# A change to a kernel

A Trainium2 kernel in raw Bass. Each change is traced through the code before it is run; then its result is given, and at the end why.

## The inputs

From the reference program:

~~~python
kernel_name = 'mk_early_fusion_embed_d1_tok_img768_r4_24fd2d'
~~~

The reference program's inputs, by name, type and shape:

~~~text
x: float32 [64, 3, 84, 84]
x_txt: int32 [64, 32]
L0_tok_w0: float32 [12, 3, 3, 3]
L0_tok_s0: float32 [12]
L0_tok_b0: float32 [12]
L0_tok_wdw: float32 [588, 1, 3, 3]
L0_tok_sdw: float32 [588]
L0_tok_bdw: float32 [588]
L0_tok_wpw: float32 [588, 12, 1, 1]
L0_tok_spw: float32 [588]
L0_tok_bpw: float32 [588]
L0_tok_w1: float32 [48, 12, 4, 4]
L0_tok_s1: float32 [48]
L0_tok_b1: float32 [48]
L0_tok_w2: float32 [48, 48, 2, 2]
L0_tok_s2: float32 [48]
L0_tok_b2: float32 [48]
L0_tok_w3: float32 [192, 48, 2, 2]
L0_tok_s3: float32 [192]
L0_tok_b3: float32 [192]
L0_txt_embedding: float32 [50257, 192]
L0_txt_pos_encoding: float32 [1, 512, 192]
L0_txt_ln_g: float32 [4, 192]
L0_txt_ln_b: float32 [4, 192]
L0_txt_in_w: float32 [4, 576, 192]
L0_txt_conv_w: float32 [4, 288, 1, 3]
L0_txt_dt_w: float32 [4, 288, 288]
L0_txt_dt_b: float32 [4, 288]
L0_txt_out_w: float32 [4, 192, 288]
L0_txt_layer_scale: float32 [4, 192]
L0_txt_final_g: float32 [192]
L0_txt_final_b: float32 [192]
L0_attn_W_qkv: float32 [192, 4608]
L0_attn_b_qkv: float32 [4608]
L0_attn_W_proj: float32 [1536, 192]
L0_attn_b_proj: float32 [192]
L0_ffn_Wr: float32 [8, 192]
L0_ffn_Wi: float32 [8, 768, 192]
L0_ffn_bi: float32 [8, 768]
L0_ffn_Wo: float32 [8, 192, 768]
L0_ffn_bo: float32 [8, 192]
~~~

## The kernel

This version passes the check below. Parts that the changes do not touch are left out, as marked.

~~~python
from contextlib import ExitStack
import concourse.bass as bass
from concourse import mybir
F32 = mybir.dt.float32
F32R = mybir.dt.float32r
BF16 = mybir.dt.bfloat16
I32 = mybir.dt.int32
U32 = mybir.dt.uint32
ALU = mybir.AluOpType
ACT = mybir.ActivationFunctionType
AX_X = mybir.AxisListType.X
BATCH = 64
D = 192
HALF = D // 2
TEXT_LEN = 32
IMG_LEN = 25
SEQ = IMG_LEN + TEXT_LEN
TOKENS = BATCH * SEQ
EPS = 1e-5
# ... lines 20 to 26 stand in the diff
    T = TEXT_LEN
    seqs_per_tile = 128 // T
    tiles = BATCH * T // 128
    TG = 4
# ... lines 31 to 37 stand in the diff
        def ps(name, shape):
            return ctx.enter_context(nc.psum_tensor("txt_ps_" + name, shape, F32))
        def sem(name):
            return ctx.enter_context(nc.semaphore("txt_" + name))
        idx = sb("idx", [128, tiles], I32)
        pos = sb("pos", [128, D])
        x = sb("x", [128, tiles, D])
# ... lines 45 to 75 stand in the diff
        gathered = [sem("gathered_%d" % g) for g in range(groups)]
        embedded = sem("embedded")
        consts_set = sem("consts_set")
        dt_bias_set = sem("dt_bias_set")
        in_w_loaded = sem("in_w_loaded")
        dt_w_loaded = sem("dt_w_loaded")
        out_raw_loaded = sem("out_raw_loaded")
        scale_halved = sem("scale_halved")
        out_w_ready = sem("out_w_ready")
        stats_done = sem("stats_done")
        var_ready = sem("var_ready")
        eps_added = sem("eps_added")
        rstd_ready = sem("rstd_ready")
        normed = sem("normed")
# ... lines 90 to 95 stand in the diff
        x2_sg_done = sem("x2_sg_done")
        ssm_ready = sem("ssm_ready")
        dt_done = sem("dt_done")
        dt_sg_done = sem("dt_sg_done")
        gate_done = sem("gate_done")
        xg_ready = sem("xg_ready")
# ... lines 102 to 106 left out
        def over_steps(eng, body):
            for g in range(groups):
                body(g, 0, g)
            with eng.Fori(1, LAYERS - 1) as layer:
                for g in range(groups):
# ... lines 112 to 117 stand in the diff
        @block.sync
        def _(sp):
            sp.dma_start(idx[:], io["txt_idx"]).then_inc(idx_loaded, 16)
            for dst, name in ((pos, "txt_pos"), (ident, "ident"), (final_g, "txt_final_g"), (final_b, "txt_final_b"),
                              (ln_gb, "txt_ln_gb"), (taps, "txt_taps"), (dt_b, "txt_dt_b")):
# ... lines 123 to 129 stand in the diff
                    sp.wait_ge(out_w_ready, layer)
# ... lines 131 to 137 stand in the diff
            with sp.Fori(1, LAYERS) as layer:
                load_layer(layer)
            rows = io["h"].rearrange("(n b t) d -> b t n d", b=seqs_per_tile, t=SEQ)
            for g in range(groups):
                sp.wait_ge(final_ready, g + 1)
                for b in range(seqs_per_tile):
                    sp.dma_start(rows[b, IMG_LEN:SEQ, g * TG:(g + 1) * TG, :],
                                 x[b * T:(b + 1) * T, g * TG:(g + 1) * TG, :]).then_inc(h_stored, 16)
            sp.wait_ge(h_stored, 16 * groups * seqs_per_tile)
        @block.gpsimd
        def _(pool):
            def gather(g):
                for t in range(g * TG, (g + 1) * TG):
                    pool.indirect_dma_start(
                        out=x[:, t, :], out_offset=None, in_=io["embedding"],
                        in_offset=bass.IndirectOffsetOnAxis(ap=idx[:, t:t + 1].bitcast(U32), axis=0),
                    ).then_inc(gathered[g], 16)
            pool.wait_ge(idx_loaded, 16)
            gather(0)
            pool.memset(minus_half[:], -0.5).then_inc(consts_set, 1)
            pool.wait_ge(consts_set, 1)
            pool.wait_ge(const_loaded, 16 * 7)
            pool.tensor_scalar(dt_bias[:], dt_b[:], -LN2, None, ALU.add).then_inc(dt_bias_set, 1)
            def inverse_deviation(n, par):
                pool.wait_ge(var_ready, n + 1)
                pool.sem_inc(wait_carrier, 1)
                pool.tensor_scalar(var_eps[:], mv[:, par, :, 1], EPS, None, ALU.add).then_inc(eps_added, 1)
                pool.wait_ge(eps_added, n + 1)
                pool.tensor_tensor(rstd[:, par, :], var_eps[:], minus_half[:], ALU.pow).then_inc(rstd_ready, 1)
# ... lines 167 to 177 stand in the diff
            gather(1)
            scale_out_weights(0)
            gather(2)
            gather(3)
            def step(i, layer, g):
                if not (isinstance(i, int) and i == steps - 1):
                    inverse_deviation(i + 1, (g + 1) % 2)
                if g == 1 and reached(layer, 1):
                    scale_out_weights(layer)
            over_steps(pool, step)
            for g in range(groups):
# ... lines 189 to 302 stand in the diff
                for t in range(TG):
                    s = dve.bn_stats(stats[:, t, :], x[:, g * TG + t, :])
                s.then_inc(stats_done, 1)
                dve.wait_ge(stats_done, n + 1)
                dve.sem_inc(wait_carrier, 1)
                for t in range(TG):
                    s = dve.bn_aggr(mv[:, par, t, :], stats[:, t, :])
                s.then_inc(var_ready, 1)
            def normalise(n, g, par):
                dve.wait_ge(rstd_ready, n + 1)
# ... lines 313 to 350 stand in the diff
                                  ALU.add).then_inc(added, 1)
            dve.wait_ge(const_loaded, 16 * 7)
            def embed(g):
                dve.wait_ge(gathered[g], 16 * TG)
# ... lines 355 to 360 stand in the diff
            def step(i, layer, g):
                more = not (isinstance(i, int) and i == steps - 1)
                if more:
                    if reached(i, 3):
                        dve.wait_ge(added, i - 2)
# ... lines 366 to 374 stand in the diff
                if reached(i, 1):
                    apply_gate(i - 1, (g - 1) % groups)
            def final_norm(g):
                dve.wait_ge(added, steps - groups + 1 + g)
                statistics(steps + g, g, g % 2)
                dve.wait_ge(rstd_ready, steps + g + 1)
                if g == 0:
                    dve.wait_ge(turned, 2 * steps)
                else:
                    dve.wait_ge(final_ready, g)
                for t in range(TG):
                    s = dve.scalar_tensor_tensor(xn[:, t, :], x[:, g * TG + t, :], mv[:, g % 2, t, 0:1], final_g[:],
                                                 ALU.subtract, ALU.mult)
                s.then_inc(scaled, 1)
                dve.wait_ge(scaled, g + 1)
                for t in range(TG):
                    s = dve.scalar_tensor_tensor(x[:, g * TG + t, :], xn[:, t, :], rstd[:, g % 2, t:t + 1], final_b[:],
                                                 ALU.mult, ALU.add)
# ... lines 393 to 403 left out
ROW = D + 2
SLOT = 128
# ... lines 406 to 408 left out
RING = 4
PAIR = 2 * SEQ
HEADS = 8
TILES = TOKENS // PAIR
SCALING = float(D) ** 0.5
def attention_stage(nc, io, slots, wait_carrier):
    GB = 4
    GT = GB * SEQ
    groups = BATCH // GB
# ... lines 418 to 424 left out
    PART = 4
    PARTS = ALL_BLOCKS // PART
    QK_PARTS = BLOCKS // PART
    PIECE = PART * 128
    PIECES = PARTS - QK_PARTS
    BIG, SMALL = 128, D - 128
    PIECES_AT = ((0,), (1, 2), (3,), (4, 5))
    with ExitStack() as ctx:
        def sb(name, shape, dt=F32):
            return ctx.enter_context(nc.sbuf_tensor("att_sb_" + name, shape, dt))
        def ps(name, shape):
            return ctx.enter_context(nc.psum_tensor("att_ps_" + name, shape, F32))
        def sem(name):
            return ctx.enter_context(nc.semaphore("att_" + name))
        ident = sb("ident", [128, 128])
# ... lines 440 to 448 left out
        mv = sb("mv", [PAIR, 2, 2])
        var_eps = sb("var_eps", [PAIR, 2])
        rstd = sb("rstd", [PAIR, 2])
# ... lines 452 to 455 left out
        xn = sb("xn", [PAIR, 2, 2 * BIG])
# ... lines 457 to 472 left out
        earlier = sb("earlier", [PAIR, 2, PAIR])
# ... lines 474 to 480 left out
        rows = sb("rows", [PAIR, RING, 2, ROW])
# ... lines 482 to 491 left out
        before = sb("before", [PAIR, 2, EXPERTS])
# ... lines 493 to 510 left out
        ring_ps = ps("ring_ps", [128, 2, 512])
# ... lines 512 to 514 left out
        out_ps = ps("out_ps", [BIG, 2, 512])
# ... lines 516 to 552 left out
        v_stored = [sem("v_stored_%d" % i) for i in range(PIECES)]
# ... lines 554 to 605 left out
        def _(sp):
            def store(group, par):
                sp.wait_ge(h1_ready, group * 2 + 2)
                sp.sem_inc(wait_carrier, 1)
                sp.dma_start(io["out"][bass.ds(group * GT, GT), :].rearrange("(t p) d -> p t d", p=PAIR), h1[:, par]
                             ).then_inc(h1_stored[par], 16)
            def load(group, par):
                if reached(group, 2):
                    sp.wait_ge(h_biased, group - 1)
                    sp.wait_ge(normed, group - 1)
                    sp.sem_inc(wait_carrier, 1)
                sp.dma_start(h_in[:, par], io["h"][bass.ds(group * GT, GT), :].rearrange("(t p) d -> p t d", p=PAIR)
                             ).then_inc(h_loaded[par], 16)
            def store_values(group, pieces):
                for piece in pieces:
                    t, part = divmod(piece, PIECES)
                    sp.wait_ge(v_read, group * 2 * PIECES + (piece + 1))
                    sp.sem_inc(wait_carrier, 1)
                    sp.dma_start(io["v"][bass.ds(group * GT + t * PAIR, PAIR), part * PIECE:(part + 1) * PIECE],
                                 v_tok[:, part, :]).then_inc(v_stored[part], 16)
            def load_values(group, j):
                b = group * GB + j
                for part in range(PIECES):
                    sp.wait_ge(v_stored[part], (group * 2 + (j // 2 + 1)) * 16)
                    sp.sem_inc(wait_carrier, 1)
# ... lines 631 to 685 left out
        def _(pool):
# ... lines 687 to 697 left out
            def add_bias(group, par, k):
# ... lines 699 to 702 left out
                for t in range(2):
                    last = pool.tensor_tensor(h1[:, par, t, :], h_in[:, par, t, :], proj_b[:], ALU.add)
# ... lines 705 to 761 left out
            def turn(group, par):
                pe.wait_ge(normed, group + 1)
                slot = ring_slot(group, par, 0)
                for h in range(2):
                    for t in range(2):
                        last = pe.transpose(slot[:, h * GT + t * PAIR:h * GT + (t + 1) * PAIR],
                                            xn[:, t, h * BIG:(h + 1) * BIG], ident[0:PAIR, 0:PAIR])
                last.then_inc(ring_done, 1)
# ... lines 770 to 1269 left out
REG = IMG // GRID
C0, C1, C2 = 3, 12, 48
SETS = 10
PER_SET = 5
UNITS = 4
UI = 8
IN_ROWS = PER_SET * C0 * 3
LANES = PER_SET * C1
XI = REG * (REG + 2)
PE_UNIT = UNITS - 1
ONES_ROW = (1.0, 16.0)
def image_stage(nc, io, wait_carrier):
# ... lines 1282 to 1284 left out
    RPX = REG * REG
    PIX = UI * RPX
    TAPS, SPOTS = 16, 9
# ... lines 1288 to 1290 left out
    RUN = BI * SPOTS
    P_DW, P_SDW, P_BDW, P_BPW, P_LEN = 0, 9, 10, 11, 12
# ... lines 1293 to 1297 left out
    STRIP = OUT_X * BATCH // 4
# ... lines 1299 to 1331 left out
    for use in (("conv1", LAST - 1, 0), ("conv1", LAST - 1, 1), ("conv2", LATE), ("conv1", LAST, 0), ("conv3", LATE),
                ("conv1", LAST, 1), ("conv2", LATE + 1), ("conv3", LATE + 1)):
        enter_ring(*use)
    with ExitStack() as ctx:
        def sb(name, shape, dt=F32):
            return ctx.enter_context(nc.sbuf_tensor("img_sb_" + name, shape, dt))
        def ps(name, shape):
            return ctx.enter_context(nc.psum_tensor("img_ps_" + name, shape, F32))
        def sem(name):
            return ctx.enter_context(nc.semaphore("img_" + name))
# ... lines 1342 to 1349 left out
        par = sb("par", [128, SETS, P_LEN])
# ... lines 1351 to 1357 left out
        taps = sb("taps", [128, 2, TAPS, RUN])
# ... lines 1359 to 1614 left out
        def _(act):
# ... lines 1616 to 1629 left out
            def take_depthwise(s, j):
# ... lines 1631 to 1634 left out
                act.activation(y1_pe[:, j].rearrange("p (b n) -> p b n", b=2), ring[:, k % 2, :, 0:2 * RPX], ACT.Gelu,
                               scale=par[:, s, P_SDW:P_SDW + 1], bias=par[:, s, P_BDW:P_BDW + 1]).then_inc(ring_emptied, 1)
            def make_taps(s, i):
# ... lines 1638 to 1641 left out
                for dy in range(4):
                    dst = taps[:, b, 4 * dy:4 * dy + 4, at:at + UI * SPOTS].rearrange("p d (b g v e) -> p b d g v e", b=4, v=3, e=3)
                    src = y2[:].rearrange("p b (d n) -> p b d n", d=4)[:, :, :, 0:2 * REG * 3].rearrange(
                        "p b d (g v w e) -> p w b d g v e", v=3, w=4, e=3)[:, dy]
                    last = act.activation(dst, src, ACT.Gelu, bias=par[:, s, P_BPW:P_BPW + 1])
                last.then_inc(taps_ready, 1)
            def take_conv1(s, b):
                k = ring_at["conv1", s, b]
                act.wait_ge(ring_filled, k + 1)
                for bank in range(2):
                    src = ring[:, k % 2, bank, 0:PER_SET * UI * SPOTS].rearrange("p (f y x) -> p f y x", y=3, x=3 * PER_SET)
                    at = b * BI + bank * UI
                    for ry in range(GRID):
# ... lines 1655 to 1660 left out
                        last = act.activation(dst, src[:, :, 0:ny, from_x:from_x + nx], ACT.Gelu,
                                              scale=sb1[:, 0:1], bias=sb1[:, 1:2])
                last.then_inc(ring_emptied, 1)
            def take_conv2(k):
                act.wait_ge(ring_filled, ring_at["conv2", k] + 1)
                for a in range(2):
                    src = ring[:, ring_at["conv2", k] % 2, a, 0:4 * STRIP].rearrange("p (d n e) -> p d n e", d=2, e=2)
                    dst = z2[:, :, a * STRIP:(a + 1) * STRIP].rearrange("p (d e) n -> p d n e", d=2)
                    last = act.activation(dst, src, ACT.Gelu, scale=sb2[:, 0:1], bias=sb2[:, 1:2])
# ... lines 1670 to 1723 left out
        def _(dve):
# ... lines 1725 to 1728 left out
            for s in range(SETS):
# ... lines 1730 to 1733 left out
                dve.tensor_scalar(total, window(s, *ORDER[0]), tap(s, *ORDER[0]), None, ALU.mult).then_inc(dw_tap, 1)
# ... lines 1735 to 1738 left out
def expert_stage(nc, io, slots, wait_carrier):
# ... lines 1740 to 1743 left out
    HB = FB // 2
    with ExitStack() as ctx:
        def sb(name, shape, dt=F32):
            return ctx.enter_context(nc.sbuf_tensor("moe_sb_" + name, shape, dt))
        def ps(name, shape):
            return ctx.enter_context(nc.psum_tensor("moe_ps_" + name, shape, F32))
        def sem(name):
            return ctx.enter_context(nc.semaphore("moe_" + name))
        ident = sb("ident", [128, 128])
# ... lines 1753 to 1767 left out
        turned = sem("turned")
# ... lines 1769 to 1785 left out
        def _(sp):
            sp.dma_start(ident[:], io["ident"]).then_inc(ident_loaded, 16)
            def load_rows(s, i):
                row = sp.value_load(slots[0:1, 0, bass.ds(s, 1)], min_val=0, max_val=SPARE)
                if reached(s, AHEAD):
                    sp.wait_ge(added, (s - (AHEAD - 1)) * 16)
                    sp.sem_inc(wait_carrier, 1)
# ... lines 1793 to 1797 left out
            def load_up(s, par):
                expert, changed = weights_of(s)
                if reached(s, 2):
                    sp.wait_ge(up_done, (s - 1) * 2)
                    sp.sem_inc(wait_carrier, 1)
                    sp.wait_ge(hidden_ready, (s - 1) * FB)
                    sp.sem_inc(wait_carrier, 1)
# ... lines 1805 to 1809 left out
            def load_down(s, par):
                expert, changed = weights_of(s)
                if reached(s, 2):
                    sp.wait_ge(bias_added, s - 1)
                    sp.sem_inc(wait_carrier, 1)
# ... lines 1815 to 1834 left out
        def _(pool):
            def add(s, i, k):
                pool.wait_ge(result_ready, s + 1)
                pool.sem_inc(wait_carrier, 1)
                if reached(s, 1):
                    pool.wait_ge(added, s * 16)
                    pool.sem_inc(wait_carrier, 1)
                pool.indirect_dma_start(io["out"], bass.IndirectOffsetOnAxis(x[:, i, D:D + 1].bitcast(U32), 0),
                                        result[:, i % 2, :], None, compute_op=ALU.add).then_inc(added, 16)
# ... lines 1844 to 1846 left out
        def _(pe):
            def turn(s, i, k):
                pe.wait_ge(rows_loaded[i], (k + 1) * 16)
                if reached(s, 2):
                    pe.wait_ge(xT_ready, s - 1)
                for h in range(2):
                    last = pe.transpose(turned_ps[:, i % 2, h * SLOT:(h + 1) * SLOT],
                                        x[:, i, h * HALF:(h + 1) * HALF], ident[:])
                last.then_inc(turned, 1)
            def up(s, i, k):
                pe.wait_ge(up_loaded[i % 2], use_of_pair(i, k) * 32)
                pe.wait_ge(xT_ready, s + 1)
                for b in range(2):
                    if reached(s, 2):
                        pe.wait_ge(hidden_ready, (s - 2) * FB + (b + 1) * HB)
                    for m in range(b * HB, (b + 1) * HB):
                        for h in range(2):
                            mm = pe.matmul(up_ps[:, (i % 2) * 2 + b, (m - b * HB) * SLOT:(m - b * HB + 1) * SLOT],
                                           up_w[:, i % 2, h, m * 128:(m + 1) * 128], xT[:, i % 2, h, :],
                                           start=(h == 0), stop=(h == 1))
                    mm.then_inc(up_done, 1)
            def down_of(s, i, k):
# ... lines 1869 to 1872 left out
                for m in range(FB):
                    mm = pe.matmul(down_ps[:, i % 2, 0:D], hidden[:, i % 2, m, :],
                                   down[:, i % 2, m * D:(m + 1) * D], start=(m == 0), stop=(m == FB - 1))
                mm.then_inc(down_done, 1)
# ... lines 1877 to 1897 left out
        def _(act):
            def gelu(s, i, k):
# ... lines 1900 to 1902 left out
                for m in range(FB):
                    if m % HB == 0:
                        act.wait_ge(up_done, s * 2 + (m // HB + 1))
                    act.activation(hidden[:, i % 2, m, :],
                                   up_ps[:, (i % 2) * 2 + m // HB, (m % HB) * SLOT:(m % HB + 1) * SLOT], ACT.Gelu,
                                   bias=up_b[:, i % 2, m:m + 1]).then_inc(hidden_ready, 1)
            over_slots(act, gelu)
        @block.vector
        def _(dve):
            def take_turned(s, i, k):
                dve.wait_ge(turned, s + 1)
# ... lines 1914 to 1917 left out
            def weigh(s, i, k):
# ... lines 1919 to 1922 left out
                dve.tensor_tensor(biased[:, i % 2], down_ps[:, i % 2, 0:D], down[:, i % 2, FB * D:(FB + 1) * D],
                                  ALU.add).then_inc(bias_added, 1)
# ... lines 1925 to 1955 left out
def _layouts(a):
    import numpy as np
    P = 128
    out = {}
    out["txt_idx"] = a["x_txt"].reshape(-1, P).T
    out["txt_pos"] = np.tile(a["L0_txt_pos_encoding"][0, :TEXT_LEN], (P // TEXT_LEN, 1))
    out["embedding"] = a["L0_txt_embedding"]
    out["ident"] = np.eye(P, dtype=np.float32)
# ... lines 1964 to 1976 stand in the diff
        tail = w[..., 128:].reshape(w.shape[0], 2, HEADS // 2, 1, 128)
        return np.concatenate([w[..., :128], tail], 3).reshape(w.shape[0], -1, 128)
    qkv_w, qkv_b = a["L0_attn_W_qkv"], a["L0_attn_b_qkv"]
    own = 2 * HEADS * D
    w = np.concatenate([blocks(qkv_w[:, :own]), qkv_w[:, own:].reshape(D, -1, 128)], 1)
    out["qkv_w"] = np.stack([w[:128], np.concatenate([w[128:], w[128:]])], 1)
    out["qk_b"] = blocks(qkv_b[None, :own])[0].T
    out["v_b"] = np.tile(qkv_b[own:].reshape(HEADS, D), (SEQ, 1)).reshape(-1, PAIR, D).transpose(1, 0, 2)
    pw = a["L0_attn_W_proj"].reshape(HEADS, D, D)
    out["proj_w"] = np.concatenate([pw[:, :128], pw[:, 128:].reshape(HEADS // 2, 128, D)]).transpose(1, 0, 2)
    out["proj_b"] = np.broadcast_to(a["L0_attn_b_proj"], (PAIR, D))
    first = np.tile(np.repeat([1.0, 0.0], SEQ), 4 * HEADS // 2)
    out["mask"] = np.stack([np.stack([first, 1 - first]), np.stack([1 - first, first]) * -1e30], 1).astype(np.float32)
    f = np.float32
    xp = np.pad(a["x"], ((0, 0), (0, 0), (1, 1), (1, 1)))
# ... lines 1992 to 2014 left out
    par = np.concatenate([by_region(a["L0_tok_wdw"]), by_region(a["L0_tok_sdw"]), by_region(a["L0_tok_bdw"]), by_region(a["L0_tok_bpw"])], 2)
# ... lines 2016 to 2019 left out
    for r in range(PER_SET):
        own = slice(r * C1, (r + 1) * C1)
# ... lines 2022 to 2061 left out
def kernel(**inputs):
# ... lines 2063 to 2067 left out
    io = {name: nc.dram_tensor("in_" + name, v.shape, mybir.dt.from_np(v.dtype), kind="ExternalInput").ap()
          for name, v in arrays.items()}
    io["out"] = nc.dram_tensor("out_dram", (TOKENS + SLOT, D), F32, kind="ExternalOutput").ap()
    io["h"] = nc.dram_tensor("h_dram", (TOKENS, D), F32).ap()
    io["v"] = nc.dram_tensor("v_dram", (TOKENS, HEADS * D), F32).ap()
    io["img_taps"] = nc.dram_tensor("img_taps_dram", (2, 2, LANES, 16 * 2 * UI * 9), F32).ap()
    io["dispatch"] = nc.dram_tensor("dispatch_dram", (SPARE + SLOT, ROW), F32).ap()
# ... lines 2075 to 2077 left out
~~~

## The check

Each version is built for the chip and then run in the instruction-level simulator with its race detector on. The run must end, and the outputs must be finite and agree with the reference within bounds. A version can fail by a data race, a semaphore race, a deadlock, NaN or inf, wrong values, a read of memory that it has not written, or a refusal by the build. The simulator fills memory that was never written with NaN and refuses most reads of bytes that still belong to an earlier tile.

## Change 1, to the kernel above

~~~diff
--- before.py
+++ after.py
@@ -20,7 +20,6 @@
 LN2 = 0.6931471805599453
 LAYERS = 4
 DI = 288
-DI_CHUNKS = DI // HALF
 def reached(step, n):
     return not isinstance(step, int) or step >= n
 def text_stage(nc, io, wait_carrier):
@@ -31,7 +30,11 @@
     groups = tiles // TG
     N = 128 * TG
     steps = LAYERS * groups
-    IN, C = 2 * DI_CHUNKS, DI_CHUNKS
+    TH = N // 2
+    REST = DI % 128
+    WIDTH = 2 * N + TH
+    PIECES = [(0, 0), (0, 1), (1, 0), (1, 1), (2, 0)]
+    SECOND = D - 128
     with ExitStack() as ctx:
         def sb(name, shape, dt=F32):
             return ctx.enter_context(nc.sbuf_tensor("txt_sb_" + name, shape, dt))
@@ -45,31 +48,34 @@
         ident = sb("ident", [128, 128])
         final_g = sb("final_g", [128, D])
         final_b = sb("final_b", [128, D])
-        ln_gb = sb("ln_gb", [HALF, LAYERS, 2, 2])
-        taps = sb("taps", [HALF, LAYERS, C, 3])
-        dt_b = sb("dt_b", [HALF, LAYERS, C])
-        dt_bias = sb("dt_bias", [HALF, LAYERS, C])
-        in_w = sb("in_w", [HALF, 2, 2 * DI])
-        dt_w = sb("dt_w", [HALF, C, DI])
-        out_raw = sb("out_raw", [HALF, C + 1, D])
-        half_scale = sb("half_scale", [HALF, D])
-        out_w = sb("out_w", [HALF, C, D])
+        ln_gb = sb("ln_gb", [128, LAYERS, 2, 2])
+        taps = sb("taps", [128, LAYERS, 3, 3])
+        dt_b = sb("dt_b", [128, LAYERS, 3])
+        dt_bias = sb("dt_bias", [128, LAYERS, 3])
+        in_w = sb("in_w", [128, 2, 2 * DI])
+        dt_w = sb("dt_w", [128, 3, DI])
+        out_raw = sb("out_raw", [128, 4, D])
+        half_scale = sb("half_scale", [128, D])
+        out_w = sb("out_w", [128, 3, D])
         minus_half = sb("minus_half", [128, TG])
         stats = sb("stats", [128, TG, 6])
         mv = sb("mv", [128, 2, TG, 2])
         var_eps = sb("var_eps", [128, TG])
         rstd = sb("rstd", [128, 2, TG])
         xn = sb("xn", [128, TG, D])
-        xnT = sb("xnT", [HALF, 2, N])
-        conv = sb("conv", [HALF, C, N])
-        conv_sg = sb("conv_sg", [HALF, C, N])
-        ssm = sb("ssm", [HALF, 2, C, N])
-        x2_sg = sb("x2_sg", [HALF, 2, C, N])
-        dt_sg = sb("dt_sg", [HALF, C, N])
-        gate = sb("gate", [HALF, C, N])
-        xg = sb("xg", [HALF, C, N])
-        turn_ps = ps("turn_ps", [HALF, 2, 512])
-        ring_ps = ps("ring_ps", [HALF, 4, 512])
+        xn_rest = sb("xn_rest", [128, TG // 2, 2, SECOND])
+        xnT = sb("xnT", [128, N + TH])
+        conv = sb("conv", [128, WIDTH])
+        conv_sg = sb("conv_sg", [128, WIDTH])
+        ssm = sb("ssm", [128, 2, WIDTH])
+        x2_sg = sb("x2_sg", [128, 2, WIDTH])
+        dt_sg = sb("dt_sg", [128, WIDTH])
+        gate = sb("gate", [128, WIDTH])
+        xg = sb("xg", [128, WIDTH])
+        x1_ps = ps("x1_ps", [128, 2, 512])
+        x2_ps = ps("x2_ps", [128, 2, 512])
+        rest_ps = ps("rest_ps", [128, 2, TH])
+        turn_ps = ps("turn_ps", [128, 512])
         out_ps = ps("out_ps", [128, TG, 256])
         idx_loaded = sem("idx_loaded")
         const_loaded = sem("const_loaded")
@@ -90,6 +96,8 @@
         turned = sem("turned")
         xnT_ready = sem("xnT_ready")
         in_done = sem("in_done")
+        x2_rest_cleared = sem("x2_rest_cleared")
+        centre_done = sem("centre_done")
         conv_tap = sem("conv_tap")
         conv_done = sem("conv_done")
         conv_sg_done = sem("conv_sg_done")
@@ -112,6 +120,14 @@
                     body(layer * groups + g, layer, g)
             for g in range(groups):
                 body((LAYERS - 1) * groups + g, LAYERS - 1, g)
+        def whole(c):
+            return slice(c * N, c * N + (N if c < 2 else TH))
+        def tokens(c, h):
+            return slice(c * N + h * TH, c * N + (h + 1) * TH)
+        def own(h, count):
+            return slice(64 * h, 64 * h + count)
+        def by_half(tile, c):
+            return tile[:, whole(c)].rearrange("p (h n) -> p h n", h=2)
         def next_layer(layer, g):
             return layer + 1 if g == groups - 1 else layer
         block = ctx.enter_context(nc.Block())
@@ -123,7 +139,7 @@
                 sp.dma_start(dst[:], io[name]).then_inc(const_loaded, 16)
             def load_layer(layer):
                 if reached(layer, 1):
-                    sp.wait_ge(in_done, layer * (groups * IN))
+                    sp.wait_ge(in_done, layer * (groups * 3))
                     sp.sem_inc(wait_carrier, 1)
                 sp.dma_start(in_w[:], io["txt_in_w"][layer]).then_inc(in_w_loaded, 16)
                 if reached(layer, 1):
@@ -131,7 +147,7 @@
                     sp.sem_inc(wait_carrier, 1)
                 sp.dma_start(out_raw[:], io["txt_out_w"][layer]).then_inc(out_raw_loaded, 16)
                 if reached(layer, 1):
-                    sp.wait_ge(dt_done, layer * (groups * C))
+                    sp.wait_ge(dt_done, layer * (groups * 2))
                     sp.sem_inc(wait_carrier, 1)
                 sp.dma_start(dt_w[:], io["txt_dt_w"][layer]).then_inc(dt_w_loaded, 16)
             load_layer(0)
@@ -167,11 +183,11 @@
             def scale_out_weights(layer):
                 pool.wait_ge(out_raw_loaded, (layer + 1) * 16)
                 pool.sem_inc(wait_carrier, 1)
-                pool.tensor_scalar(half_scale[:], out_raw[:, C, :], 0.5, None, ALU.mult).then_inc(scale_halved, 1)
+                pool.tensor_scalar(half_scale[:], out_raw[:, 3, :], 0.5, None, ALU.mult).then_inc(scale_halved, 1)
                 pool.wait_ge(scale_halved, layer + 1)
                 if reached(layer, 1):
                     pool.wait_ge(out_done, layer * groups)
-                for c in range(C):
+                for c in range(3):
                     last = pool.tensor_tensor(out_w[:, c, :], out_raw[:, c, :], half_scale[:], ALU.mult)
                 last.then_inc(out_w_ready, 1)
             inverse_deviation(0, 0)
@@ -189,114 +205,187 @@
                 inverse_deviation(steps + g, g % 2)
         @block.tensor
         def _(pe):
-            def turn(i, g):
+            def turn(i, g, rest_free):
                 pe.wait_ge(normed, i + 1)
                 if reached(i, 1):
                     pe.wait_ge(xnT_ready, i * 2)
+                for t in range(TG):
+                    last = pe.transpose(turn_ps[:, t * 128:(t + 1) * 128], xn[:, t, 0:128], ident[:])
+                last.then_inc(turned, 1)
+                rest_free()
+                for t in range(TG // 2):
+                    last = pe.transpose(rest_ps[:, 1, t * 128:(t + 1) * 128], xn_rest[:, t].rearrange("p h d -> p (h d)"), ident[:])
+                last.then_inc(turned, 1)
+            def project(out, first):
+                def tall(c, h, starts):
+                    columns = slice(first + c * 128, first + (c + 1) * 128)
+                    return pe.matmul(out[:, h, c * TH:(c + 1) * TH], in_w[:, 0, columns], xnT[:, tokens(0, h)],
+                                     start=starts, stop=not starts)
+                def short(c, h, starts):
+                    columns = slice(first + c * 128, first + (c + 1) * 128)
+                    return pe.matmul(out[:, h, c * TH:(c + 1) * TH], in_w[own(h, SECOND), 1, columns],
+                                     xnT[own(h, SECOND), N:N + TH], start=starts, stop=not starts)
                 for h in range(2):
-                    for t in range(TG):
-                        last = pe.transpose(turn_ps[:, h, t * 128:(t + 1) * 128],
-                                            xn[:, t, h * HALF:(h + 1) * HALF], ident[:])
-                    last.then_inc(turned, 1)
-            def ring_free(i, k):
-                if k == 0:
-                    if reached(i, 1):
-                        pe.wait_ge(x2_sg_done, i * C)
-                elif k < 4:
-                    if reached(i, 2):
-                        pe.wait_ge(dt_sg_done, (i - 2) * C + k)
-                elif k < 7:
-                    pe.wait_ge(conv_done, i * C + (k - 3))
-                else:
-                    pe.wait_ge(x2_sg_done, i * C + (k - 6))
+                    short(0, h, True)
+                for h in range(2):
+                    tall(0, h, False)
+                for h in range(2):
+                    tall(1, h, True)
+                for h in range(2):
+                    mm = short(1, h, False)
+                mm.then_inc(in_done, 1)
+            def project_rest():
+                columns = slice(4 * 128, 2 * DI)
+                for h in range(2):
+                    pe.matmul(rest_ps[own(h, 2 * REST), 0, :], in_w[own(h, SECOND), 1, columns],
+                              xnT[own(h, SECOND), N:N + TH], start=True, stop=False)
+                for h in range(2):
+                    mm = pe.matmul(rest_ps[own(h, 2 * REST), 0, :], in_w[:, 0, columns], xnT[:, tokens(0, h)],
+                                   start=False, stop=True)
+                mm.then_inc(in_done, 1)
             def in_projection(i, layer, g):
                 if g == 0:
                     pe.wait_ge(in_w_loaded, (layer + 1) * 16)
                 pe.wait_ge(xnT_ready, (i + 1) * 2)
-                for k in range(IN):
-                    ring_free(i, k)
-                    for h in range(2):
-                        mm = pe.matmul(ring_ps[:, (g * (IN + C) + k) % 4, :], in_w[:, h, k * HALF:(k + 1) * HALF],
-                                       xnT[:, h, :], start=(h == 0), stop=(h == 1))
-                    mm.then_inc(in_done, 1)
-            def dt_product(i, g_now, layer, g, free):
+                if reached(i, 2):
+                    pe.wait_ge(dt_sg_done, (i - 1) * 3)
+                project(x1_ps, 0)
+                if reached(i, 1):
+                    pe.wait_ge(x2_sg_done, i * 4)
+                project(x2_ps, 2 * 128)
+                project_rest()
+            def dt_product(i, layer, g, free, rest_free):
                 if g == 0:
                     pe.wait_ge(dt_w_loaded, (layer + 1) * 16)
-                pe.wait_ge(ssm_ready, (i + 1) * C)
-                for m in range(C):
-                    free(m)
-                    for c in range(C):
-                        mm = pe.matmul(ring_ps[:, (g_now * (IN + C) + IN + m) % 4, :], dt_w[:, c, m * HALF:(m + 1) * HALF],
-                                       ssm[:, g % 2, c, :], start=(c == 0), stop=(c == C - 1))
-                    mm.then_inc(dt_done, 1)
+                pe.wait_ge(ssm_ready, i + 1)
+                free()
+                par = g % 2
+                def tall(m, h, starts):
+                    for c in range(2):
+                        mm = pe.matmul(x1_ps[:, h, m * TH:(m + 1) * TH], dt_w[:, c, m * 128:(m + 1) * 128],
+                                       ssm[:, par, tokens(c, h)], start=(starts and c == 0), stop=(not starts and c == 1))
+                    return mm
+                def short(m, h, starts):
+                    return pe.matmul(x1_ps[:, h, m * TH:(m + 1) * TH], dt_w[own(h, REST), 2, m * 128:(m + 1) * 128],
+                                     ssm[own(h, REST), par, whole(2)], start=starts, stop=not starts)
+                for h in range(2):
+                    short(0, h, True)
+                for h in range(2):
+                    tall(0, h, False)
+                for h in range(2):
+                    tall(1, h, True)
+                for h in range(2):
+                    mm = short(1, h, False)
+                mm.then_inc(dt_done, 1)
+                rest_free()
+                for h in range(2):
+                    pe.matmul(rest_ps[own(h, REST), 0, :], dt_w[own(h, REST), 2, 256:DI],
+                              ssm[own(h, REST), par, whole(2)], start=True, stop=False)
+                for c in range(2):
+                    for h in range(2):
+                        mm = pe.matmul(rest_ps[own(h, REST), 0, :], dt_w[:, c, 256:DI], ssm[:, par, tokens(c, h)],
+                                       start=False, stop=(c == 1))
+                mm.then_inc(dt_done, 1)
             def out_product(i, layer, g):
                 if g == 0:
                     pe.wait_ge(out_w_ready, layer + 1)
-                pe.wait_ge(xg_ready, (i + 1) * C)
+                pe.wait_ge(xg_ready, i + 1)
                 if reached(i, 1):
                     pe.wait_ge(added, i)
-                for t in range(TG):
-                    for c in range(C):
-                        mm = pe.matmul(out_ps[:, t, 0:D], xg[:, c, t * 128:(t + 1) * 128], out_w[:, c, :],
-                                       start=(c == 0), stop=(c == C - 1))
+                def tall(t, starts):
+                    for c in range(2):
+                        mm = pe.matmul(out_ps[:, t, 0:D], xg[:, c * N + t * 128:c * N + (t + 1) * 128], out_w[:, c, :],
+                                       start=(starts and c == 0), stop=(not starts and c == 1))
+                    return mm
+                def short(t, starts):
+                    rows, at = own(t // 2, REST), 2 * N + t % 2 * 128
+                    return pe.matmul(out_ps[:, t, 0:D], xg[rows, at:at + 128], out_w[rows, 2, :], start=starts, stop=not starts)
+                for t in (0, 2):
+                    short(t, True)
+                for t in (0, 2):
+                    tall(t, False)
+                for t in (1, 3):
+                    tall(t, True)
+                for t in (1, 3):
+                    mm = short(t, False)
                 mm.then_inc(out_done, 1)
             pe.wait_ge(const_loaded, 16 * 7)
-            turn(0, 0)
+            turn(0, 0, lambda: None)
             def step(i, layer, g):
+                def rest_read():
+                    pe.wait_ge(conv_done, (i + 1) * 5)
+                    pe.wait_ge(x2_sg_done, (i + 1) * 4)
+                def rest_turned():
+                    if not (isinstance(i, int) and i == steps - 1):
+                        pe.wait_ge(xnT_ready, (i + 2) * 2)
                 in_projection(i, layer, g)
                 if reached(i, 2):
                     out_product(i - 2, layer if g >= 2 else layer - 1, (g - 2) % groups)
                 if not (isinstance(i, int) and i == steps - 1):
-                    turn(i + 1, (g + 1) % groups)
+                    turn(i + 1, (g + 1) % groups, rest_read)
                 if reached(i, 1):
-                    dt_product(i - 1, g, layer if g >= 1 else layer - 1, (g - 1) % groups,
-                               lambda m: ring_free(i, IN + m))
+                    dt_product(i - 1, layer if g >= 1 else layer - 1, (g - 1) % groups, rest_read, rest_turned)
             over_steps(pe, step)
             out_product(steps - 2, LAYERS - 1, groups - 2)
-            pe.wait_ge(conv_done, steps * C)
-            pe.wait_ge(x2_sg_done, steps * C)
-            pe.wait_ge(dt_sg_done, (steps - 1) * C)
-            dt_product(steps - 1, 0, LAYERS - 1, groups - 1, lambda m: None)
+            pe.wait_ge(dt_sg_done, (steps - 1) * 3)
+            dt_product(steps - 1, LAYERS - 1, groups - 1, lambda: None, lambda: None)
             out_product(steps - 1, LAYERS - 1, groups - 1)
         @block.scalar
         def _(act):
             def take_turned(i, layer):
                 if reached(i, 1):
-                    act.wait_ge(in_done, i * IN)
-                for h in range(2):
-                    act.wait_ge(turned, i * 2 + (h + 1))
+                    act.wait_ge(in_done, i * 3)
+                for part, src in ((0, turn_ps[:]), (1, rest_ps[:, 1, :])):
+                    act.wait_ge(turned, i * 2 + (part + 1))
                     act.sem_inc(wait_carrier, 1)
-                    act.activation(xnT[:, h, :], turn_ps[:, h, :], ACT.Identity, scale=ln_gb[:, layer, 0, h:h + 1],
-                                   bias=ln_gb[:, layer, 1, h:h + 1]).then_inc(xnT_ready, 1)
-            def gate_sigmoids(i, layer, g, slot_g):
-                for m in range(C):
-                    act.wait_ge(dt_done, i * C + (m + 1))
-                    if m == 0 and reached(i, 1):
-                        act.wait_ge(gate_done, i * C)
-                    act.sem_inc(wait_carrier, 1)
-                    act.activation(dt_sg[:, m, :], ring_ps[:, (slot_g * (IN + C) + IN + m) % 4, :], ACT.Sigmoid,
-                                   bias=dt_bias[:, layer, m:m + 1]).then_inc(dt_sg_done, 1)
+                    act.activation(xnT[:, part * N:N + part * TH], src, ACT.Identity, scale=ln_gb[:, layer, 0, part:part + 1],
+                                   bias=ln_gb[:, layer, 1, part:part + 1]).then_inc(xnT_ready, 1)
+            def gate_sigmoids(i, layer):
+                act.wait_ge(dt_done, i * 2 + 1)
+                if reached(i, 1):
+                    act.wait_ge(gate_done, i)
+                act.sem_inc(wait_carrier, 1)
+                for c in range(2):
+                    act.activation(by_half(dt_sg, c), x1_ps[:, :, c * TH:(c + 1) * TH], ACT.Sigmoid,
+                                   bias=dt_bias[:, layer, c:c + 1]).then_inc(dt_sg_done, 1)
+                act.wait_ge(dt_done, i * 2 + 2)
+                act.sem_inc(wait_carrier, 1)
+                act.activation(dt_sg[:, whole(2)], rest_ps[:, 0, :], ACT.Sigmoid,
+                               bias=dt_bias[:, layer, 2:3]).then_inc(dt_sg_done, 1)
             act.wait_ge(const_loaded, 16 * 7)
             act.wait_ge(dt_bias_set, 1)
+            act.wait_ge(x2_rest_cleared, 2)
             take_turned(0, 0)
             def step(i, layer, g):
-                for c in range(C):
-                    act.wait_ge(in_done, i * IN + (C + c + 1))
-                    if c == 0 and reached(i, 2):
-                        act.wait_ge(xg_ready, (i - 1) * C)
-                    act.activation(x2_sg[:, g % 2, c, :], ring_ps[:, (g * (IN + C) + C + c) % 4, :],
+                act.wait_ge(in_done, i * 3 + 1)
+                if reached(i, 1):
+                    act.wait_ge(ssm_ready, i)
+                act.sem_inc(wait_carrier, 1)
+                for c in range(2):
+                    act.activation(by_half(conv, c), x1_ps[:, :, c * TH:(c + 1) * TH], ACT.Copy,
+                                   scale=taps[:, layer, c, 1:2]).then_inc(centre_done, 1)
+                act.wait_ge(in_done, i * 3 + 2)
+                if reached(i, 2):
+                    act.wait_ge(gate_done, i - 1)
+                for c in range(2):
+                    act.activation(by_half(x2_sg[:, g % 2], c), x2_ps[:, :, c * TH:(c + 1) * TH],
                                    ACT.Sigmoid).then_inc(x2_sg_done, 1)
-                for c in range(C):
-                    act.wait_ge(conv_done, i * C + (c + 1))
-                    if c == 0 and reached(i, 1):
-                        act.wait_ge(ssm_ready, i * C)
-                    act.activation(conv_sg[:, c, :], conv[:, c, :], ACT.Sigmoid).then_inc(conv_sg_done, 1)
+                act.wait_ge(in_done, i * 3 + 3)
+                act.sem_inc(wait_carrier, 1)
+                act.activation(conv[:, whole(2)], rest_ps[:, 0, :], ACT.Copy, scale=taps[:, layer, 2, 1:2]).then_inc(centre_done, 1)
+                for h in range(2):
+                    act.activation(x2_sg[own(h, REST), g % 2, whole(2)], rest_ps[64 * h + REST:64 * h + 2 * REST, 0, :],
+                                   ACT.Sigmoid).then_inc(x2_sg_done, 1)
+                act.wait_ge(conv_done, i * 5 + 4)
+                act.activation(conv_sg[:, 0:2 * N], conv[:, 0:2 * N], ACT.Sigmoid).then_inc(conv_sg_done, 1)
+                act.wait_ge(conv_done, i * 5 + 5)
+                act.activation(conv_sg[:, whole(2)], conv[:, whole(2)], ACT.Sigmoid).then_inc(conv_sg_done, 1)
                 if not (isinstance(i, int) and i == steps - 1):
                     take_turned(i + 1, next_layer(layer, g))
                 if reached(i, 1):
-                    gate_sigmoids(i - 1, layer if g >= 1 else layer - 1, (g - 1) % groups, g)
+                    gate_sigmoids(i - 1, layer if g >= 1 else layer - 1)
             over_steps(act, step)
-            gate_sigmoids(steps - 1, LAYERS - 1, groups - 1, 0)
+            gate_sigmoids(steps - 1, LAYERS - 1)
         @block.vector
         def _(dve):
             def statistics(n, g, par):
@@ -313,38 +402,40 @@
                 if reached(n, 1):
                     dve.wait_ge(turned, n * 2)
                 for t in range(TG):
-                    s = dve.tensor_scalar(xn[:, t, :], x[:, g * TG + t, :], mv[:, par, t, 0:1], rstd[:, par, t:t + 1],
-                                          ALU.subtract, ALU.mult)
+                    dve.tensor_scalar(xn[:, t, 0:128], x[:, g * TG + t, 0:128], mv[:, par, t, 0:1], rstd[:, par, t:t + 1],
+                                      ALU.subtract, ALU.mult)
+                for t in range(TG):
+                    s = dve.tensor_scalar(xn_rest[:, t % 2, t // 2, :], x[:, g * TG + t, 128:D], mv[:, par, t, 0:1],
+                                          rstd[:, par, t:t + 1], ALU.subtract, ALU.mult)
                 s.then_inc(normed, 1)
-            def convolve(i, layer, g):
-                for c in range(C):
-                    seq = ring_ps[:, (g * (IN + C) + c) % 4, :].rearrange("p (s l) -> p s l", l=T)
-                    out = conv[:, c, :].rearrange("p (s l) -> p s l", l=T)
-                    dve.wait_ge(in_done, i * IN + (c + 1))
-                    dve.tensor_scalar(out, seq, taps[:, layer, c, 1:2], None, ALU.mult).then_inc(conv_tap, 1)
-                    dve.wait_ge(conv_tap, i * (2 * C) + (2 * c + 1))
+            def convolve(i, layer, first, last):
+                pieces = PIECES[first:last]
+                dve.wait_ge(centre_done, i * 3 + (pieces[-1][0] + 1))
+                def source_and_sum(c, h):
+                    seq = (rest_ps[:, 0, :] if c == 2 else x1_ps[:, h, c * TH:(c + 1) * TH]).rearrange("p (s l) -> p s l", l=T)
+                    return seq, conv[:, tokens(c, h)].rearrange("p (s l) -> p s l", l=T)
+                for c, h in pieces:
+                    seq, out = source_and_sum(c, h)
                     dve.scalar_tensor_tensor(out[:, :, 1:T], seq[:, :, 0:T - 1], taps[:, layer, c, 0:1], out[:, :, 1:T],
                                              ALU.mult, ALU.add).then_inc(conv_tap, 1)
-                    dve.wait_ge(conv_tap, i * (2 * C) + (2 * c + 2))
+                for n, (c, h) in enumerate(pieces):
+                    seq, out = source_and_sum(c, h)
+                    dve.wait_ge(conv_tap, i * 5 + (first + n + 1))
                     dve.scalar_tensor_tensor(out[:, :, 0:T - 1], seq[:, :, 1:T], taps[:, layer, c, 2:3], out[:, :, 0:T - 1],
                                              ALU.mult, ALU.add).then_inc(conv_done, 1)
             def silu(i, g):
                 if reached(i, 2):
-                    dve.wait_ge(dt_done, (i - 1) * C)
-                for c in range(C):
-                    dve.wait_ge(conv_sg_done, i * C + (c + 1))
-                    dve.tensor_tensor(ssm[:, g % 2, c, :], conv[:, c, :], conv_sg[:, c, :],
-                                      ALU.mult).then_inc(ssm_ready, 1)
+                    dve.wait_ge(dt_done, (i - 1) * 2)
+                dve.wait_ge(conv_sg_done, (i + 1) * 2)
+                dve.tensor_tensor(ssm[:, g % 2], conv[:], conv_sg[:], ALU.mult).then_inc(ssm_ready, 1)
             def apply_gate(i, g):
+                dve.wait_ge(dt_sg_done, (i + 1) * 3)
+                dve.wait_ge(x2_sg_done, (i + 1) * 4)
+                dve.scalar_tensor_tensor(gate[:], dt_sg[:], 1.0, x2_sg[:, g % 2], ALU.add, ALU.mult).then_inc(gate_done, 1)
                 if reached(i, 1):
                     dve.wait_ge(out_done, i)
-                for c in range(C):
-                    dve.wait_ge(dt_sg_done, i * C + (c + 1))
-                    dve.scalar_tensor_tensor(gate[:, c, :], dt_sg[:, c, :], 1.0, x2_sg[:, g % 2, c, :],
-                                             ALU.add, ALU.mult).then_inc(gate_done, 1)
-                for c in range(C):
-                    dve.wait_ge(gate_done, i * C + (c + 1))
-                    dve.tensor_tensor(xg[:, c, :], gate[:, c, :], ssm[:, g % 2, c, :], ALU.mult).then_inc(xg_ready, 1)
+                dve.wait_ge(gate_done, i + 1)
+                dve.tensor_tensor(xg[:], gate[:], ssm[:, g % 2], ALU.mult).then_inc(xg_ready, 1)
             def add_residual(i, g):
                 dve.wait_ge(out_done, i + 1)
                 dve.tensor_tensor(x[:, g * TG:(g + 1) * TG, :], x[:, g * TG:(g + 1) * TG, :], out_ps[:, :, 0:D],
@@ -355,6 +446,8 @@
                 for t in range(g * TG, (g + 1) * TG):
                     dve.tensor_tensor(x[:, t, :], x[:, t, :], pos[:], ALU.add).then_inc(embedded, 1)
                 dve.wait_ge(embedded, (g + 1) * TG)
+            for par in range(2):
+                dve.memset(x2_sg[:, par, whole(2)], 0.0).then_inc(x2_rest_cleared, 1)
             embed(0)
             statistics(0, 0, 0)
             normalise(0, 0, 0)
@@ -366,9 +459,11 @@
                     else:
                         embed(i + 1)
                     statistics(i + 1, (g + 1) % groups, (g + 1) % 2)
-                convolve(i, layer, g)
+                convolve(i, layer, 0, 2)
                 if more:
                     normalise(i + 1, (g + 1) % groups, (g + 1) % 2)
+                convolve(i, layer, 2, 4)
+                convolve(i, layer, 4, 5)
                 if reached(i, 2):
                     add_residual(i - 2, (g - 2) % groups)
                 silu(i, g)
@@ -1964,13 +2059,22 @@
     out["txt_final_g"] = np.broadcast_to(a["L0_txt_final_g"], (P, D))
     out["txt_final_b"] = np.broadcast_to(a["L0_txt_final_b"], (P, D))
     gb = np.stack([a["L0_txt_ln_g"], a["L0_txt_ln_b"]], 1)
-    out["txt_ln_gb"] = gb.reshape(LAYERS, 2, 2, HALF).transpose(3, 0, 1, 2)
-    out["txt_taps"] = a["L0_txt_conv_w"].reshape(LAYERS, DI_CHUNKS, HALF, 3).transpose(2, 0, 1, 3)
-    out["txt_dt_b"] = a["L0_txt_dt_b"].reshape(LAYERS, DI_CHUNKS, HALF).transpose(2, 0, 1)
-    out["txt_in_w"] = a["L0_txt_in_w"].reshape(LAYERS, 2 * DI, 2, HALF).transpose(0, 3, 2, 1)
-    out["txt_dt_w"] = a["L0_txt_dt_w"].reshape(LAYERS, DI, DI_CHUNKS, HALF).transpose(0, 3, 2, 1)
-    ow = a["L0_txt_out_w"].reshape(LAYERS, D, DI_CHUNKS, HALF).transpose(0, 3, 2, 1)
-    ls = np.broadcast_to(a["L0_txt_layer_scale"][:, None, None, :], (LAYERS, HALF, 1, D))
+    def by_rows(w):
+        tail = np.pad(w[256:], ((0, 64 - DI % 128),) + ((0, 0),) * (w.ndim - 1))
+        return np.stack([w[:128], w[128:256], np.concatenate([tail, tail])], 1)
+    def first_and_rest(w):
+        return np.stack([w[:128], np.concatenate([w[128:], w[128:]])], 1)
+    def per_layer(w, rows):
+        return np.stack([rows(w[i]) for i in range(LAYERS)])
+    out["txt_ln_gb"] = np.stack([first_and_rest(gb[i].T) for i in range(LAYERS)], 1).transpose(0, 1, 3, 2)
+    out["txt_taps"] = per_layer(a["L0_txt_conv_w"].reshape(LAYERS, DI, 3), by_rows).transpose(1, 0, 2, 3)
+    out["txt_dt_b"] = per_layer(a["L0_txt_dt_b"], by_rows).transpose(1, 0, 2)
+    in_w = a["L0_txt_in_w"]
+    in_w = np.concatenate([in_w[:, :256], in_w[:, DI:DI + 256], in_w[:, 256:DI], in_w[:, DI + 256:]], 1).transpose(0, 2, 1)
+    out["txt_in_w"] = per_layer(in_w, first_and_rest)
+    out["txt_dt_w"] = per_layer(a["L0_txt_dt_w"].transpose(0, 2, 1), by_rows)
+    ow = per_layer(a["L0_txt_out_w"].transpose(0, 2, 1), by_rows)
+    ls = np.broadcast_to(a["L0_txt_layer_scale"][:, None, None, :], (LAYERS, P, 1, D))
     out["txt_out_w"] = np.concatenate([ow, ls], 2)
     def blocks(w):
         w = w.reshape(-1, 2, HEADS // 2, 2, D)
~~~

### Trace

1. Hunks in order.
   - Constants: `DI_CHUNKS` goes. With N = 512, TH = 256, REST = 32, WIDTH = 1280 and SECOND = 64, the 288 channels split as 128+128+32.
   - SBUF tiles go to 128 partitions, with new `xn_rest` and narrower `conv`, `ssm`, `gate`, `xg`.
   - PSUM becomes `x1_ps`, `x2_ps`, `rest_ps`, `turn_ps`, `out_ps`.
   - New semaphores `x2_rest_cleared`, `centre_done`, and helpers `whole`, `tokens`, `own`, `by_half`.
   - sync: counts become 3 per step for `in_done` and 2 for `dt_done`. gpsimd: literal 3 replaces C.
   - tensor: turn, projections, dt and out products are rewritten with row halves.
   - scalar: centre tap moves here. vector: split convolve, fused silu and gate, memset of `x2_sg` tails.
   - Host layouts are rebuilt.

2. Space. PSUM: 4 KiB + 4 KiB + 2 KiB + 2 KiB + 4 KiB = 16 KiB per partition, exactly 8 banks. Both halves of `rest_ps` share one bank. In SBUF the work tiles shrink from 1536 to 1280 columns, and `xn_rest` adds 256 floats against 256 saved in `xnT`. No growth of note.

3. Host layouts. `by_rows` pads 32 tail rows by `64 - DI % 128` = 32 and duplicates them to 128 rows. Taps become [128,4,3,3], `dt_b` [128,4,3] and `dt_w` [128,3,288]; `out_w` with the scale is [128,4,192], matching `out_raw[:, 3, :]`. The `in_w` columns are x1 0–255, x2 256–511, x1 tail 512–543, x2 tail 544–575. That agrees with `project(x1_ps, 0)`, `project(x2_ps, 2 * 128)` and `slice(4 * 128, 2 * DI)`. `ln_gb` ends as [128, layer, g/b, part], as `ln_gb[:, layer, 0, part:part + 1]` reads it.

4. Token placement. `xn_rest[:, t % 2, t // 2, :]` puts tile t = 2h+u at [u, h]. The transpose of `xn_rest[:, u]` gives rows 64h.. and columns 128u. `tokens(0, h)` covers tiles 2h and 2h+1, so tall and short contract the same tokens. In out, `own(t // 2, REST)` with `2 * N + t % 2 * 128` picks the same tile. Right for t = 0, 1, 2, 3.

5. Accumulation bits. Does a start in one column group wipe another open group in the bank? In `x1_ps` bank h, c=0 opens by short and closes by tall before `tall(1, h, True)` opens c=1. `out_ps` holds t=0,1 in one bank and 2,3 in the other; the order (0,2) then (1,3) closes a group before the next start there. `project_rest` starts on partitions 0–63 and 64–127 separately, so each clears its own quadrants; dt uses quadrants 0 and 2. Nothing open is cleared.

6. Row tiles. Short h=0 and h=1 run in row groups 0 and 64. In `x1_ps` they hit different banks; in `rest_ps` they share a bank but write different quadrants (partitions 0 and 64). The Trainium skill's PSUM page reports the measured collision per bank × quadrant, so these stay apart. The short/tall pairs share row groups and complete in program order.

7. Unwritten data. `project_rest` writes 64 partitions per h, all 128 in total. `conv[:, whole(2)]` multiplies the x2 rows by zero taps, giving 0. dt rewrites only rows 64h..64h+31, while the others hold the finite x2 projection, so `dt_sg` is finite. The padding rows of `x2_sg` come from the memset; ACT waits `x2_rest_cleared` 2 before writing the live rows. Gate is (dt_sg+1)·0 = 0 there. No NaN source.

8. PE waits. At i=0 only `xnT_ready` 2 is needed. At i=1, x1 and the rest bank are free because step 0's turn waited `conv_done` 5 and `x2_sg_done` 4, and `xnT_ready` 4 covers ACT's read of the turned half. At i=5: `dt_sg_done` 12 covers dt 0..3, the last being issued in step 4; `x2_sg_done` 20 frees x2. Turn(6) writes `rest_ps[:, 1]` after `conv_done` 30 and `x2_sg_done` 24. dt(4) writes the rest bank after `xnT_ready` 14, so ACT's read of the other half has ended. At i=15 no turn follows, so no wait is due; the final dt needs 45 of `dt_sg_done`, which dt 0..14 give.

9. ACT and DVE reuse. `conv` and `conv_sg` at step i are rewritten after `ssm_ready` i, one per silu. `x2_sg[g % 2]` is rewritten after `gate_done` i-1, i.e. gate(i-2), its last reader. `ssm` is rewritten after `dt_done` (i-1)·2, and DVE's own xg(i-2) read is covered by the `out_done` i-1 wait in add_residual(i-2), since out_product(i-2) waited `xg_ready` i-1. `dt_sg` waits `gate_done` i; `xg` waits `out_done`. `conv_tap` and `conv_done` add 5 per step: waits i·5+1..5 match first = 0, 2, 4.

10. Cycle question at step i: turn rest needs all of `conv_done`, while DVE issues normalise(i+1) between pieces. Normalise needs `rstd_ready` from pool and `turned` (i+1)·2 from the previous turn. The last piece needs `centre_done` 3i+3, which ACT gives after `gate_done` i-1 from DVE step i-1. ACT then does take_turned and the gate sigmoids; of these two, PE's dt waits only for `xnT_ready` from take_turned. No cycle.

11. ACT against DVE in PSUM. After `centre_done` 3i+1, DVE reads `x1_ps[:, h, 0:256]` while ACT's c=1 instruction reads columns 256–511 of the same banks. Likewise the x2 tail read by ACT and the c=2 taps on DVE share the rest bank. The Trainium skill's PSUM page says two engines reading one bank × quadrant can collide, so on silicon this overlap is hazardous. No bytes are written by either, so by bytes it is no data race; whether the detector counts read against read is not shown. It stays an open risk for the forecast.

12. Operands. ACT reads partitions 32–63 and 96–127 and writes 0–31 and 64–95, all quadrant starts with 32 lanes. Copy takes a per-partition scale, as activation allows. Each DVE op has at most one PSUM tensor, and its SBUF inputs start at partition 0.

13. Weighing. Counts, layouts, groups and PE bank hand-overs hold. The riskiest new access is PE's dt write into the rest bank beside ACT's read of the turned half, closed by `pe.wait_ge(xnT_ready, (i + 2) * 2)`. The unclosed item is the read-read bank overlap of step 11, which would show as B if counted. With no write in it, the forecast is a pass, held with moderate confidence.

Verdict before the run: it passes the check (chance of passing: 62 in 100).

### Result

The version failed with a data race.

~~~text
PsumBankConflict: PSUM bank conflict (core 0): DVE READ(txt_ps_x1_ps) and the earlier Activation READ(txt_ps_x1_ps) both use PSUM bank 0, partitions 0-31, and nothing orders them: the earlier instruction is Activation instruction #369 and engine DVE is only synchronized with Activation instructions through #368.
Prior Instruction I-5374 : ACT Activation out=[dt.float32@txt_sb_conv_set+512:[[1280, 128], [1, 512]]] in=[dt.float32@txt_ps_x1_ps_set+256:[[1024, 128], [512, 2], [1, 256]], 0, dt.float32@txt_sb_taps_set+4:[[36, 128], [1, 1]], 0] func=ActivationFunctionType.Copy  update:S[txt_centre_done]++1
Current Instruction I-6016 : DVE TensorScalarPtr wait:S[txt_centre_done]>=1 out=[dt.float32@txt_sb_conv_set+1:[[1280, 128], [32, 8], [1, 31]]] in=[dt.float32@txt_ps_x1_ps_set:[[1024, 128], [32, 8], [1, 31]], dt.float32@txt_sb_taps_set:[[36, 128], [1, 1]], dt.float32@txt_sb_conv_set+1:[[1280, 128], [32, 8], [1, 31]]] op0=AluOpType.mult reverse0=False op1=AluOpType.add reverse1=False apply_transpose=False is_tensor_scalar_addr=False is_scalar_tensor_tensor=True is_tensor_tensor_scan=False negate_second_output=False  update:S[txt_conv_tap]++1
~~~

## Trying a fix

Step 11 found both overlaps. Here `centre_done` >= 1 covers Activation #368, while #369, the c=1 copy, still reads bank 0 beside DVE's c=0 read. The first wait needs 3i+2; for `rest_ps`, DVE needs `x2_sg_done` (i+1)*4 too.

~~~diff
--- before.py
+++ after.py
@@ -411,5 +411,7 @@
             def convolve(i, layer, first, last):
                 pieces = PIECES[first:last]
-                dve.wait_ge(centre_done, i * 3 + (pieces[-1][0] + 1))
+                dve.wait_ge(centre_done, i * 3 + min(pieces[-1][0] + 2, 3))
+                if last == 5:
+                    dve.wait_ge(x2_sg_done, (i + 1) * 4)
                 def source_and_sum(c, h):
                     seq = (rest_ps[:, 0, :] if c == 2 else x1_ps[:, h, c * TH:(c + 1) * TH]).rearrange("p (s l) -> p s l", l=T)
~~~

Both c=0 and c=1 pieces now follow the two `x1_ps` copies, and c=2 follows all three ACT reads of `rest_ps`. The new waits need only ACT work whose `gate_done` requirement comes from DVE's previous step, so no cycle appears, and counts stay 3 and 4 per step. No tile grows. The remaining risk is a different conflict or a wrong value hidden behind the first stop. Chance of passing: 82 in 100.

The patched version stopped with an error in the simulator.

~~~text
RuntimeError: Attempt to wait on semaphore #123 moe_result_ready but uncleared and last updated by img_h_stored
~~~

### A second try, on top of the first

The first fault is gone: the bank conflict no longer shows, and the run reaches the expert stage, where another fault appears. Semaphore #123 serves `moe_result_ready` but was last updated as `img_h_stored`. Change 1 adds two text semaphores, `x2_rest_cleared` and `centre_done`, and removes none. Every stage draws its semaphores from one NeuronCore's supply; the growth likely pushes the expert stage onto numbers already used, through allocation lines not printed. The repair gives back both. The memset precedes `normed` in DVE order, and ACT reaches its tail write through `normed`, `turned` and `xnT_ready`. The centre copies precede x2 sigmoids in ACT order, so `x2_sg_done` at 4i+1 covers the first two copies and 4i+4 everything. That keeps every existing count.

~~~diff
--- before.py
+++ after.py
@@ -97,6 +97,4 @@
         xnT_ready = sem("xnT_ready")
         in_done = sem("in_done")
-        x2_rest_cleared = sem("x2_rest_cleared")
-        centre_done = sem("centre_done")
         conv_tap = sem("conv_tap")
         conv_done = sem("conv_done")
@@ -355,5 +353,4 @@
             act.wait_ge(const_loaded, 16 * 7)
             act.wait_ge(dt_bias_set, 1)
-            act.wait_ge(x2_rest_cleared, 2)
             take_turned(0, 0)
             def step(i, layer, g):
@@ -364,5 +361,5 @@
                 for c in range(2):
                     act.activation(by_half(conv, c), x1_ps[:, :, c * TH:(c + 1) * TH], ACT.Copy,
-                                   scale=taps[:, layer, c, 1:2]).then_inc(centre_done, 1)
+                                   scale=taps[:, layer, c, 1:2])
                 act.wait_ge(in_done, i * 3 + 2)
                 if reached(i, 2):
@@ -373,5 +370,5 @@
                 act.wait_ge(in_done, i * 3 + 3)
                 act.sem_inc(wait_carrier, 1)
-                act.activation(conv[:, whole(2)], rest_ps[:, 0, :], ACT.Copy, scale=taps[:, layer, 2, 1:2]).then_inc(centre_done, 1)
+                act.activation(conv[:, whole(2)], rest_ps[:, 0, :], ACT.Copy, scale=taps[:, layer, 2, 1:2])
                 for h in range(2):
                     act.activation(x2_sg[own(h, REST), g % 2, whole(2)], rest_ps[64 * h + REST:64 * h + 2 * REST, 0, :],
@@ -411,7 +408,5 @@
             def convolve(i, layer, first, last):
                 pieces = PIECES[first:last]
-                dve.wait_ge(centre_done, i * 3 + min(pieces[-1][0] + 2, 3))
-                if last == 5:
-                    dve.wait_ge(x2_sg_done, (i + 1) * 4)
+                dve.wait_ge(x2_sg_done, i * 4 + (4 if last == 5 else 1))
                 def source_and_sum(c, h):
                     seq = (rest_ps[:, 0, :] if c == 2 else x1_ps[:, h, c * TH:(c + 1) * TH]).rearrange("p (s l) -> p s l", l=T)
@@ -450,5 +445,5 @@
                 dve.wait_ge(embedded, (g + 1) * TG)
             for par in range(2):
-                dve.memset(x2_sg[:, par, whole(2)], 0.0).then_inc(x2_rest_cleared, 1)
+                dve.memset(x2_sg[:, par, whole(2)], 0.0)
             embed(0)
             statistics(0, 0, 0)
~~~

The text stage returns to its earlier number of semaphores, so later stages should draw the same numbers as in the passing kernel. The bank ordering stays: each wait counts an ACT instruction issued after the relevant reads. Waiting for the first x2 sigmoid adds a need for `in_done` 3i+2 and `gate_done` i-1, neither of which depends on this step's convolution. The risk is an unprinted allocation rule, or wrong values seen only at the end. Chance of passing: 85 in 100.

The patched version passed the check.

The pass bears out the added order and the return to the earlier semaphore count; the allocation rule stays a guess at left-out lines, the `rest_ps` wait was never tested alone, and the patched version was not run on a chip. The conflict is cured with more order than needed: x1 taps now also wait for `in_done` 3i+2 and one x2 Sigmoid, giving up that overlap. Both semaphores of the change go. The wait at 4i+4 counts the last read of `rest_ps` itself, not an instruction issued after it; the order it gives is the same.

## Why change 1 failed

The Trainium skill's PSUM page decides the first fault: ScalarE and VectorE must not use one bank and quadrant together, even for reads of disjoint columns. Before the change, DVE alone read the x1 products in `ring_ps`, each in a bank of its own.

The second run adds that a number still uncleared from another semaphore may not be waited on.

A chip would be harmed if the reads overlap in time: `PSUM_COLLISION` and wrong data. This kernel on a chip: not run.

The trace in hindsight. Step 11 named the exact pair and its hazard on silicon, and left open what the detector counts. The wait value 3i+1 against two x1 Copies per step had already settled that nothing orders them. The false step is 13: "With no write in it, the forecast is a pass" takes it that a conflict needs a write, which the PSUM page denies.

Step 11's other suspicion, ACT's x2-tail Sigmoids beside DVE's c=2 taps in the `rest_ps` bank, was also real by the same rule: the increment of `centre_done` to 3i+3 precedes those Sigmoids. No message names that pair. The patched version closes it by waiting for `x2_sg_done` at 4i+4.

Step 8's "only `xnT_ready` 2 is needed" leaves out `in_w_loaded` 16; the fault does not turn on it. Step 1 listed the two new semaphores, but step 2 weighed PSUM and SBUF only, so the growth in semaphores went unweighed.

To carry over. When two of TensorE, ScalarE and VectorE use one PSUM bank, check that a wait covers the other engine's earlier accesses to that bank and quadrant, even when both only read and their columns are disjoint. Count added semaphores as well as added space.
